# A change to a kernel

A Trainium2 kernel in raw Bass. Each change is traced through the code before it is run; then its result is given, and at the end why.

## The inputs

From the reference program:

~~~python
kernel_name = 'mk_metaformer_d4_conv_nhwc128_r4_2532b5'
~~~

The reference program's inputs, by name, type and shape:

~~~text
x: float32 [1, 128, 128, 32]
L0_conv_ln_in_w: float32 [32]
L0_conv_ln_in_b: float32 [32]
L0_conv_Wga: float32 [32, 32]
L0_conv_bga: float32 [32]
L0_conv_Wla: float32 [32, 32]
L0_conv_bla: float32 [32]
L0_conv_Wgb: float32 [32, 32]
L0_conv_bgb: float32 [32]
L0_conv_Wlb: float32 [32, 32]
L0_conv_blb: float32 [32]
L0_conv_ln_o_w: float32 [32]
L0_conv_ln_o_b: float32 [32]
L0_conv_Wgo: float32 [32, 32]
L0_conv_bgo: float32 [32]
L0_conv_Wlo: float32 [32, 32]
L0_conv_blo: float32 [32]
L0_ffn_gate_w: float32 [16, 32]
L0_ffn_gate_b: float32 [16]
L0_ffn_weight1: float32 [16, 33, 128]
L0_ffn_weight2: float32 [16, 129, 32]
L1_conv_mask: float32 [1, 128, 128]
L1_conv_w_ap: float32 [32, 32]
L1_conv_b_ap: float32 [32]
L1_conv_w_ag: float32 [32, 32]
L1_conv_b_ag: float32 [32]
L1_conv_w_bp: float32 [32, 32]
L1_conv_b_bp: float32 [32]
L1_conv_w_bg: float32 [32, 32]
L1_conv_b_bg: float32 [32]
L1_conv_w_g: float32 [32, 32]
L1_conv_b_g: float32 [32]
L1_conv_w_z: float32 [32, 32]
L1_conv_b_z: float32 [32]
L1_conv_ln_in_w: float32 [32]
L1_conv_ln_in_b: float32 [32]
L1_conv_ln_out_w: float32 [32]
L1_conv_ln_out_b: float32 [32]
L1_ffn_W: float32 [32, 32]
L1_ffn_V: float32 [32, 32]
L1_ffn_gamma: float32 [32]
L1_ffn_beta: float32 [32]
L2_conv_W: float32 [9, 32, 32]
L2_ffn_W: float32 [32, 32]
L2_ffn_V: float32 [32, 32]
L2_ffn_gamma: float32 [32]
L2_ffn_beta: float32 [32]
L3_conv_norm_g: float32 [32]
L3_conv_norm_b: float32 [32]
L3_conv_w1: float32 [32, 64]
L3_conv_b1: float32 [64]
L3_conv_w2: float32 [32, 64]
L3_conv_b2: float32 [64]
L3_conv_wg: float32 [32, 32]
L3_conv_bg: float32 [32]
L3_conv_onorm_g: float32 [32]
L3_conv_onorm_b: float32 [32]
L3_conv_wo: float32 [32, 32]
L3_conv_bo: float32 [32]
L3_ffn_router_w: float32 [32, 8]
L3_ffn_router_b: float32 [8]
L3_ffn_expert_w: float32 [8, 32, 32]
L3_ffn_expert_b: float32 [8, 32]
~~~

## The kernel

This version passes the check below. Parts that the changes do not touch are left out, as marked.

~~~python
from contextlib import ExitStack
import concourse.bass as bass
from concourse import mybir
from concourse.alu_op_type import AluOpType as ALU
F32 = mybir.dt.float32
I32 = mybir.dt.int32
BF16 = mybir.dt.bfloat16
ACT = mybir.ActivationFunctionType
AX = mybir.AxisListType
N = 128
C = 32
G, S = 4, 32
NC = N * C
GC = G * C
BANK = 512
Q = 8
LAG = 2
LOADS = 4
SQ = S // Q
E0, K0, H0 = 16, 8, 128
SEG = N // E0
SEGI = N // SEG
SEGT = SEGI * N
E3 = 8
SLOTS = 4
HALF_ROWS = G * C // 2
TAPS = 9
CHUNK = 16
WARM = 12
ROUNDS = ((CHUNK - WARM, WARM, 0), (0, CHUNK, WARM))
STEPS = WARM + CHUNK
STREAMS = 2
NCH = NC // CHUNK
NS = NCH // STREAMS
NCH_N = N // CHUNK
NS_N = NCH_N // STREAMS
STREAM_ORDER = ((0, 1), (1, 0))
ROWCH = N // CHUNK
ROWS_S = ROWCH // STREAMS
GENERAL_ROUNDS = G * NCH - 1
GENERAL_SCANS = ROWCH - 1
EPS, EPS_C = 1e-5, 1e-6
# ... lines 43 to 49 stand in the diff
FIXED_TOL = 2.0 ** -22
SCAN_TOL = 2.0 * FIXED_TOL
PAR = {}
_at = 0
for _name, _count in (
    [(f"{l}_w", 160) for l in ("L0", "L1", "L3")] + [(f"{l}_wo", 32) for l in ("L0", "L1", "L3")]
    + [(f"{l}_{v}", 1) for l in ("L0", "L1", "L3") for v in ("lnw", "lnb", "low", "lob")]
    + [("gate", E0), ("gate_b", 1), ("conv", TAPS * C)]
    + [(f"{l}_{v}", n) for l in ("R1", "R2") for v, n in (("W", C), ("VT", C), ("gamma", 1), ("beta", 1))]
    + [("router", E3), ("expert", E3 * C)]
):
    PAR[_name] = (_at, _count)
    _at += _count
NPAR = _at
ROW = {}
_at = 0
for _name, _count in ([(f"{l}_b", 160) for l in ("L0", "L1", "L3")] + [(f"{l}_bo", 32) for l in ("L0", "L1", "L3")]
                      + [("router_b", E3), ("expert_b", E3 * C)]):
    ROW[_name] = (_at, _count)
    _at += _count
NROW = _at
class Stage:
    def __init__(self, name, src, dst, scratch, eps, e2):
        self.name, self.s, self.at = name, {}, {}
        self.src, self.dst, self.scratch = src, dst, scratch
        self.eps, self.e2 = eps, e2
        self.ready = None
        self.function = None
        self.banks_free = []
        self.outputs_of = None
        self.wbank = self.wcol = 0
def build(nc, x_d, par_d, row_d, mask_d, w1_d, w2_d, w2l_d, out_d):
    with ExitStack() as ctx:
        def sb(name, shape, dt=F32):
            return ctx.enter_context(nc.sbuf_tensor(name, shape, dt))
        def sem(name):
            return ctx.enter_context(nc.semaphore(name))
        XR = sb("x_rows", [N, NC])
        XC = sb("x_cols", [N, NC])
        Z = sb("z", [N, NC])
        SQR = sb("squares", [N, NC])
        ZT = sb("z_t", [GC, S, N])
        AB = sb("ab", [N, 2 * NC])
        BT = ZT
        GATE = sb("gate", [N, NC])
        SIG = sb("sig", [N, SLOTS, 2 * GC])
        TMP = sb("tmp", [N, 2, 2 * BANK])
        par = sb("par", [GC, NPAR])
        row = sb("row", [1, NROW])
        mask = sb("mask", [N, N])
        stats = sb("stats", [N, 4, N])
        moments = sb("moments", [N, Q, SQ * G, 3])
        ident = sb("ident", [N, N])
        d32 = sb("d32", [N, C])
        d16 = sb("d16", [N, E0])
        e16 = sb("e16", [E0, SEG, E0])
        m4 = sb("m4", [N, G])
        m2 = sb("m2", [N, 2])
        m8 = sb("m8", [N, SEG])
        cent = sb("cent", [GC, GC])
        same32 = sb("same32", [N, G, C])
        same16 = sb("same16", [N, SEG, E0])
        shift = sb("shift", [N, N])
        eps = sb("eps", [N, 4])
        onesf = sb("onesf", [1, N])
        warm_out = sb("warm_out", [1, 32])
        wp = {l: sb(f"wp_{l}", [GC, 2, 5 * C]) for l in TRIS}
        wo = {l: sb(f"wo_{l}", [GC, 2, GC]) for l in TRIS}
        bo = {l: sb(f"bo_{l}", [N, C]) for l in TRIS}
        scaled = {l: sb(f"scaled_{l}", [GC, 5 * C]) for l in TRIS}
        wotmp = {l: sb(f"wotmp_{l}", [GC, GC + C]) for l in TRIS}
        lnb_at = {l: sb(f"lnb_at_{l}", [C, GC]) for l in TRIS}
        last = sb("last", [C, G, C])
        fold = sb("fold", [GC, GC])
        gw = sb("gw", [GC, 2, N])
        PSUM = ctx.enter_context(nc.psum_tensor("psum", [N, 8 * BANK], F32))
        def bank(b, cols=BANK, n=1):
            return PSUM[:, b * BANK:b * BANK + (n - 1) * BANK + cols]
        def blocks(t):
            return t[:, 0:NC].rearrange("p (g s c) -> p g s c", g=G, s=S)
        def pcol(name, rows=GC):
            a, n = PAR[name]
            return par[0:rows, a:a + n]
        def prow(name):
            a, n = ROW[name]
            return row[0:1, a:a + n]
# ... lines 136 to 141 stand in the diff
        const_dve = sem("const_dve")
        const_act = sem("const_act")
        X_LOADED = [[(x_in[q * LOADS // Q], 16 * G)] for q in range(Q)]
        families = {
            "norm": "moments:8 std:8 rstd:8 centred:8 z:8",
            "turn": "zt_ps:8 zt:8",
            "weights": "w_half:4 w_dve:4 w_pe:1",
            "ones": "one:8",
            "tri": "zt_ps:8 zt:8 proj:32 sig:32 gate:32 lin:32 k_ps:8 k_act:4 k_dve:4 kt_ps:8 kt:8"
                   " o_ps:8 o_sq:8 o_sum:8 o_std:8 o_rstd:8 o_rg:8 o_mul:8 xg:8 xb:8 done:8",
            "turn_x": "ps:8 act:4 dve:4",
            "rec": "w_half:2 w_dve:1 w_pe:1 wx_ps:8 wx:8 bn:4 bnc:2 bn_ps:3 std1:1 bnw:5 step_ps:56 step_y0:29 step_y1:29 edge_ps:2"
                   " edge:3 chk:4 chk_ps:1 flag:2 y_ps:8 done:8",
        }
        shared = {}
        def stage(name, kinds, own="", src=None, dst=None, scratch=None, eps=0, e2=0.0):
            L = Stage(name, src, dst, scratch, eps, e2)
            for kind in kinds.split():
                if kind not in shared:
                    shared[kind] = [0, {}]
                    for word in families[kind].split():
                        shared[kind][1][word.split(":")[0]] = sem(f"{kind}_{word.split(':')[0]}")
                before, sems = shared[kind]
                shared[kind][0] += 1
                for word in families[kind].split():
                    key, n = word.split(":")
                    L.s[key], L.at[key] = sems[key], before * int(n)
            for key in own.split():
                L.s[key], L.at[key] = sem(f"{name}_{key}"), 0
            return L
        def wait_all(eng, levels):
            for s, v in levels:
                eng.wait_ge(s, v)
        t0 = stage("L0", "norm weights ones tri", "bt_ps bt_act bt_dve", src=XC, scratch=XR, eps=0, e2=EPS)
        f0 = stage("F0", "norm turn", "w_dve lg_ps lg_act pad best top neg cand_ps cand fin mk_ps mk sel exp esum tot_ps tot w wt_ps"
                   " wt_act wt_dve pool_ps pl plt_ps plt h_ps h o_ps outm_ps outm y_ps done", src=XC, eps=1, e2=0.0)
        t1 = stage("L1", "norm weights ones tri", src=XC, scratch=XR, eps=0, e2=EPS)
        r1 = stage("R1", "norm turn rec", "g_ps g_y0 g_y1 g_edge_ps g_edge g_turned", src=XC, eps=1, e2=0.0)
        v1 = stage("V1", "turn_x", src=XC, dst=XR)
        sc = stage("SC", "norm turn", "pads w_dve w_pool conv row0 row1 kept size chk chk_ps flag g_conv g_row0 g_row1 g_turned"
                   " y_ps done", src=XR, eps=2, e2=0.0)
        v2 = stage("V2", "turn_x", src=XR, dst=XC)
        r2 = stage("R2", "norm turn rec", "g_ps g_y0 g_y1 g_edge_ps g_edge g_turned", src=XC, eps=1, e2=0.0)
        t3 = stage("L3", "norm weights ones tri", src=XC, scratch=XR, eps=0, e2=EPS)
        f3 = stage("F3", "norm ones turn", "w_dve w_pe rank hot rt_ps top diff sg e_ps e_mul e_half e_last e_quart e_sum done", src=XC, eps=1, e2=0.0)
        x_done = lambda L: [(L.s["done"], L.at["done"] + S // 4)]
        x_chunks = lambda L: [[(L.s["done"], L.at["done"] + q + 1)] for q in range(Q)]
        turned = lambda L: [(L.s["act"], L.at["act"] + 4), (L.s["dve"], L.at["dve"] + 4)]
        t0.ready = X_LOADED
        f0.ready = x_chunks(t0)
        t1.ready = [[(f0.s["done"], min(2 * (q % 4) + 2 + SEGI * (q // 4), SEGI // 2))] for q in range(Q)]
        r1.ready = x_chunks(t1)
        v1.ready = x_done(r1)
        sc.ready = [turned(v1)] * Q
        v2.ready = x_done(sc)
        r2.ready = [turned(v2)] * Q
        t3.ready = x_chunks(r2)
        f3.ready = x_chunks(t3)
        for L in (t0, t1, t3, f3):
            L.function = ACT.Sigmoid
        f0.function = ACT.Exp
        f0.outputs_of, r1.outputs_of = t0, t1
        t3.banks_free = x_done(r2)
        f3.early_banks_free = [(t3.s["o_mul"], t3.at["o_mul"] + S // 4 - 2)]
        f3.banks_free = [(t3.s["o_mul"], t3.at["o_mul"] + S // 4)]
        def ln_parts():
            return [stats[:, k, :].rearrange("p (q s g) -> p q s g", q=Q, g=G) for k in (0, 3)]
# ... lines 209 to 214 left out
        LN_STEPS = Q + LAG
        def last_channel(L):
            return C - 1 if "one" in L.s else C
        def ln_dve_step(dve, L, u):
            X4 = by_block(L.src) if L is sc else blocks(L.src).rearrange("p g s c -> p s g c")
            Z4 = by_block(Z)
            STD, RSTD = ln_parts()
            q, before = u, u - 1
            if 0 <= q < Q:
                wait_all(dve, L.ready[q])
                for s in range(SQ):
                    for g in range(0, G, 2):
                        k = s * G + g
                        m = dve.bn_stats(moments[:, q, k:k + 2, :].rearrange("p k m -> p (k m)"),
                                         X4[:, SQ * q + s, g:g + 2, :].rearrange("p g c -> p c g"))
                m.then_inc(L.s["moments"], 1)
            if 0 <= before < Q:
                r, c = slice(SQ * before, SQ * u), last_channel(L)
                dve.wait_ge(L.s["std"], L.at["std"] + before + 1)
                dve.reciprocal(RSTD[:, before], STD[:, before]).then_inc(L.s["rstd"], 1)
                dve.wait_ge(L.s["moments"], L.at["moments"] + before + 1)
                dve.tensor_tensor(Z4[:, r, :, 0:c], X4[:, r, :, 0:c],
                                  ln_moment(before, 1).unsqueeze(3).to_broadcast([N, SQ, G, c]), ALU.subtract)\
                    .then_inc(L.s["centred"], 1)
        def ln_act_step(act, L, u):
            STD, _ = ln_parts()
            q = u
            if 0 <= q < Q:
# ... lines 243 to 245 left out
                if q == Q - 1 and L.function is not None:
                    warm_table(act, L.function)
            q = u - LAG
            if 0 <= q < Q:
                act.wait_ge(L.s["zt_ps"], L.at["zt_ps"] + q + 1)
                dst = ZT[:, 4 * q:4 * q + 4, :]
                if L is sc:
                    dst = RIN[:, :, 4 * q:4 * q + 4].rearrange("p i n -> p n i")
                if L is r1 or L is r2:
                    dst = ZTIME[:, :, 4 * q:4 * q + 4].rearrange("p n s -> p s n")
                act.activation(dst, bank(q % 2).rearrange("p (s n) -> p s n", s=4), ACT.Copy).then_inc(L.s["zt"], 1)
        def ln_pool_step(pool, L, u):
            q = u - 1
            if 0 <= q < Q:
# ... lines 260 to 267 left out
        def ln_dve(dve, L):
            for u in range(LN_STEPS):
                ln_dve_step(dve, L, u)
        def ln_act(act, L):
            warm_table(act, ACT.Sqrt)
            act.wait_ge(const_pool, POOL_CONSTS)
            for u in range(LN_STEPS):
                ln_act_step(act, L, u)
        def ln_pool(pool, L):
            for u in range(LN_STEPS):
# ... lines 278 to 285 left out
        def turn_pe(pe, L, b, src, ps="zt_ps", act="zt_act", dve="zt_dve"):
# ... lines 287 to 291 left out
        def turn_copy(eng, L, b, dst, done, ps="zt_ps"):
# ... lines 293 to 298 left out
        def wait_output_read(pe, L, b):
            T = L.outputs_of
            if T is not None and b % 2 == 0 and b < 6:
# ... lines 302 to 348 left out
            dve.tensor_scalar(fold[:, :].rearrange("p (g c) -> p g c", g=G), m4[:, :].unsqueeze(2).to_broadcast(g_c),
                              d32[:, C - 1:C], -1.0, ALU.mult, ALU.mult).then_inc(const_dve, 1)
            dve.wait_ge(const_dve, 10)
            dve.tensor_tensor(fold[:, :], fold[:, :], ident[:, :], ALU.add).then_inc(const_dve, 1)
            dve.tensor_tensor(m2[:, :], m4[:, 0:2], m4[:, 2:4], ALU.add).then_inc(const_dve, 1)
        def fold_biases(pe, out, w, b, lnb_at=None, w0=None):
            pe.matmul(out, fold[:, :], w, start=True, stop=False)
            if lnb_at is not None:
                pe.matmul(out, lnb_at, w0, start=False, stop=False)
            return pe.matmul(out, last[0:1, :, :], b, start=False, stop=True)
        def by_groups(w, k):
            shape = [GC, k, G, C]
            return w.rearrange("p (k c) -> p k c", k=k).unsqueeze(2).to_broadcast(shape), \
                m4[:, :].unsqueeze(1).unsqueeze(3).to_broadcast(shape)
        TRI_W = 4
        def tri_weights1_dve(dve, L):
            l, sm = L.name, L.s["w_half"]
            dve.tensor_scalar(scaled[l][:, :], pcol(f"{l}_w"), pcol(f"{l}_lnw"), None, ALU.mult).then_inc(sm, 1)
            dve.tensor_scalar(wotmp[l][:, GC:], pcol(f"{l}_wo"), pcol(f"{l}_low"), None, ALU.mult).then_inc(sm, 1)
            dve.tensor_scalar(lnb_at[l][:, :], last[:, :, :].rearrange("p g c -> p (g c)"), pcol(f"{l}_lnb", C), None,
                              ALU.mult).then_inc(sm, 1)
            dve.wait_ge(sm, L.at["w_half"] + 2)
            dve.tensor_tensor(wotmp[l][:, 0:GC].rearrange("p (g c) -> p g c", g=G),
                              wotmp[l][:, GC:].unsqueeze(1).to_broadcast([GC, G, C]),
                              m4[:, :].unsqueeze(2).to_broadcast([GC, G, C]), ALU.mult).then_inc(sm, 1)
        def tri_weights2_dve(dve, L):
            l, sm = L.name, L.s["w_dve"]
            dve.wait_ge(L.s["w_pe"], L.at["w_pe"] + 1)
            dve.wait_ge(const_dve, DVE_CONSTS)
            dve.tensor_tensor(wp[l][:, :, :], bank(L.wbank)[:, 0:5 * C].unsqueeze(1).to_broadcast([GC, 2, 5 * C]),
                              m2[:, :].unsqueeze(2).to_broadcast([GC, 2, 5 * C]), ALU.mult).then_inc(sm, 1)
            dve.tensor_copy(bo[l][:, :], bank(L.wbank)[:, 160:192]).then_inc(sm, 1)
            dve.tensor_copy(wo[l][:, 0, :], bank(L.wbank)[:, 192:320]).then_inc(sm, 1)
            dve.tensor_copy(wo[l][:, 1, :], cent[:, :]).then_inc(sm, 1)
        def tri_weights_pe(pe, L):
            l = L.name
            pe.wait_ge(const_dve, DVE_CONSTS)
            pe.wait_ge(L.s["w_half"], L.at["w_half"] + TRI_W)
            pe.matmul(bank(L.wbank)[:, 160:192], pcol(f"{l}_lob", C).to_broadcast([C, N]), pcol(f"{l}_wo", C),
                      start=True, stop=False)
            pe.matmul(bank(L.wbank)[:, 160:192], onesf[:, :], prow(f"{l}_bo"), start=False, stop=True)
            pe.matmul(bank(L.wbank)[:, 192:320], cent[:, :], wotmp[l][:, 0:GC], start=True, stop=True)
            fold_biases(pe, bank(L.wbank)[:, 0:5 * C], scaled[l][:, :], prow(f"{l}_b"), lnb_at[l][:, :], pcol(f"{l}_w", C))\
                .then_inc(L.s["w_pe"], 1)
        TRI_LN = 5
        KB = [2, 3, 4, 5]
        def slot_bank(s):
            return 2 * ((s + 1) % SLOTS)
        def slot(s):
            o = slot_bank(s) * BANK
            return PSUM[:, o:o + 2 * BANK].rearrange("p (h f) -> p h f", h=2)[:, :, 0:2 * 5 * C]\
                .rearrange("p h (g w) -> p h g w", g=2)
        def tri_pe(pe, L):
            l = L.name
            def project(s):
                pe.wait_ge(L.s["zt"], L.at["zt"] + (s // 4 + 1 if s < SLOTS - 1 else S // 4))
                if s >= SLOTS:
                    pe.wait_ge(L.s["lin"], L.at["lin"] + s - SLOTS + 1)
                for h in range(2):
                    rows = slice(h * HALF_ROWS, (h + 1) * HALF_ROWS)
                    m = pe.matmul(bank(slot_bank(s) + h, 2 * 5 * C), ZT[rows, s, :], wp[l][rows, :, :],
                                  start=True, stop=True)
                m.then_inc(L.s["proj"], 1)
            ahead = 4 if L.banks_free else 2
            for b in range(S // 4):
                turn_z_pe(pe, L, b)
                if b == ahead:
                    pe.wait_ge(L.s["w_dve"], L.at["w_dve"] + TRI_W)
                    wait_all(pe, L.banks_free)
                if ahead <= b < ahead + SLOTS - 1:
                    project(b - ahead)
            for s in range(SLOTS - 1, S):
                project(s)
            pe.wait_ge(L.s["lin"], L.at["lin"] + S)
            pe.wait_ge(L.s["zt"], L.at["zt"] + S // 4)
            lhs, rhs = ABt[:, 1], ABt[:, 0]
            if L is t0:
                lhs, rhs = BT, ABt[:, 0]
                for b in range(C // 4):
                    turn_pe(pe, L, b, lambda c: ABt[:, 1, c, :], "bt_ps", "bt_act", "bt_dve")
            for b in range(C // 4):
                if L is t0:
                    pe.wait_ge(L.s["bt_dve" if b % 2 else "bt_act"], L.at["bt_dve" if b % 2 else "bt_act"] + b // 2 + 1)
                if b >= 4:
                    pe.wait_ge(L.s["k_dve" if b % 2 else "k_act"], L.at["k_dve" if b % 2 else "k_act"] + b // 2 - 1)
                for k in range(4):
                    c = 4 * b + k
                    m = pe.matmul(bank(KB[b % 4])[:, k * N:(k + 1) * N], lhs[:, c, :], rhs[:, c, :],
                                  start=True, stop=True)
                m.then_inc(L.s["k_ps"], 1)
            def out_project(b):
                pe.wait_ge(L.s["kt"], L.at["kt"] + b + 1)
                if b >= 3:
                    pe.wait_ge(L.s["o_mul"], L.at["o_mul"] + b - 2)
                for k in range(4):
                    for h in range(2):
                        rows = slice(h * HALF_ROWS, (h + 1) * HALF_ROWS)
                        m = pe.matmul(o_bank(b)[:, h, k, :, :], ZT[rows, 4 * b + k, :], wo[l][rows, :, rows],
                                      start=True, stop=True)
                m.then_inc(L.s["o_ps"], 1)
            pe.wait_ge(L.s["k_act"], L.at["k_act"] + 4)
            pe.wait_ge(L.s["k_dve"], L.at["k_dve"] + 4)
            for b in range(S // 4):
                if b >= 2:
                    pe.wait_ge(L.s["kt"], L.at["kt"] + b - 1)
                for k in range(4):
                    m = pe.transpose(bank(b % 2)[:, k * N:(k + 1) * N], block_of(Z)(4 * b + k), ident[:, :])
                m.then_inc(L.s["kt_ps"], 1)
                if b >= 1:
                    out_project(b - 1)
            out_project(S // 4 - 1)
        def o_bank(b):
            o = (2 + 2 * (b % 3)) * BANK
            return PSUM[:, o:o + 2 * BANK].rearrange("p (h s w f) -> p h s w f", h=2, s=4, w=2)
        def k_copy(eng, L, b):
            eng.wait_ge(L.s["k_ps"], L.at["k_ps"] + b + 1)
            out = Z[:, :].rearrange("p (s g c) -> p c g s", g=G, c=C)[:, 4 * b:4 * b + 4]
            src = bank(KB[b % 4]).rearrange("p (c g s) -> p c g s", c=4, g=G)
            if b % 2:
                eng.tensor_copy(out, src).then_inc(L.s["k_dve"], 1)
            else:
                eng.activation(out, src, ACT.Copy).then_inc(L.s["k_act"], 1)
        def tri_act(act, L, after):
            for s in range(S):
                act.wait_ge(L.s["proj"], L.at["proj"] + s + 1)
                act.activation(GATE[:, s * GC:(s + 1) * GC].rearrange("p (h g c) -> p h g c", h=2, g=2),
                               slot(s)[:, :, :, 4 * C:], ACT.Sigmoid).then_inc(L.s["gate"], 1)
                if s >= SLOTS:
                    act.wait_ge(L.s["lin"], L.at["lin"] + s - SLOTS + 1)
                act.activation(SIG[:, s % SLOTS, :].rearrange("p (h g w) -> p h g w", h=2, g=2),
                               slot(s)[:, :, :, 0:2 * C], ACT.Sigmoid).then_inc(L.s["sig"], 1)
            if L is t0:
# ... lines 481 to 493 left out
            for t in range(TRI_LN + LN_STEPS if after else S // 4 + 2):
# ... lines 495 to 524 left out
        def tri_dve(dve, L, after, between={}):
            for s in range(S):
# ... lines 527 to 530 left out
                if L is t1:
# ... lines 532 to 535 left out
            if L is t0:
# ... lines 537 to 556 left out
            for t in range(TRI_LN + LN_STEPS if after else S // 4 + 4):
# ... lines 558 to 563 left out
                if after:
                    ln_dve_step(dve, after, t - TRI_LN)
        def tri_pool(pool, L, after):
# ... lines 567 to 573 left out
            for t in range(TRI_LN + LN_STEPS if after else S // 4 + 4):
# ... lines 575 to 629 left out
        def f0_pe(pe):
# ... lines 631 to 642 left out
            tri_weights_pe(pe, t1)
# ... lines 644 to 723 left out
        def f0_dve(dve):
# ... lines 725 to 794 left out
            for b in range(SEGI // 2):
# ... lines 796 to 801 left out
                if b % 2:
                    ln_dve_step(dve, t1, b // 2)
            for u in range(SEGI // 4, LN_STEPS):
                ln_dve_step(dve, t1, u)
# ... lines 806 to 816 left out
        for L in (r1, r2):
# ... lines 818 to 935 left out
        def rec_pool(pool, L):
            pool.wait_ge(L.s["z"], L.at["z"] + Q)
# ... lines 938 to 944 left out
        def rec_dve(dve, L, after):
# ... lines 946 to 953 left out
            dve.tensor_tensor(mv[:, 2:3], mv[:, 0:1], bank(6, 1), ALU.subtract).then_inc(L.s["bn"], 1)
            dve.wait_ge(L.s["bn"], L.at["bn"] + 2)
            dve.tensor_tensor(mv[:, 3:4], mv[:, 2:3], mv[:, 2:3], ALU.mult).then_inc(L.s["bn"], 1)
            dve.wait_ge(L.s["bn"], L.at["bn"] + 3)
            dve.tensor_tensor(mv[:, 4:5], mv[:, 3:4], mv[:, 1:2], ALU.add).then_inc(L.s["bn"], 1)
            dve.wait_ge(L.s["bn_ps"], L.at["bn_ps"] + 2)
            dve.tensor_copy(mv[:, 5:6], bank(7, 1)).then_inc(L.s["bnc"], 1)
            dve.wait_ge(L.s["std1"], L.at["std1"] + 1)
            dve.reciprocal(mv[:, 7:8], mv[:, 6:7]).then_inc(L.s["bnw"], 1)
            dve.wait_ge(L.s["bnw"], L.at["bnw"] + 1)
            dve.tensor_tensor(mv[:, 8:9], mv[:, 7:8], pcol(f"{L.name}_gamma"), ALU.mult).then_inc(L.s["bnw"], 1)
            dve.wait_ge(L.s["bnw"], L.at["bnw"] + 2)
            dve.tensor_tensor(mv[:, 11:12], bank(6, 1), mv[:, 8:9], ALU.mult).then_inc(L.s["bnc"], 1)
            dve.wait_ge(L.s["bnc"], L.at["bnc"] + 2)
            dve.tensor_tensor(mv[:, 9:10], pcol(f"{L.name}_beta"), mv[:, 11:12], ALU.subtract).then_inc(L.s["bnw"], 1)
            dve.tensor_scalar(W["wbn"][:, :], W["wbd"][:, :], mv[:, 8:9], None, ALU.mult).then_inc(L.s["bnw"], 1)
            dve.wait_ge(L.s["bn_ps"], L.at["bn_ps"] + 3)
            dve.tensor_copy(W["wbnt"][:, :], bank(6, GC)).then_inc(L.s["bnw"], 1)
            dve.wait_ge(L.s["edge_ps"], L.at["edge_ps"] + 1)
            dve.tensor_copy(Y[:, 0, 0:1], bank(4, 1)).then_inc(L.s["edge"], 1)
            dve.tensor_copy(Y[:, 0, 1:], Y[:, N, 0:S - 1]).then_inc(L.s["edge"], 1)
            dve.tensor_copy(old[:, :, :], inner).then_inc(L.s["edge"], 1)
            for h in range(STREAMS):
                dve.wait_ge(L.s[f"step_y{h}"], L.at[f"step_y{h}"] + STEPS + 1)
            dve.wait_ge(L.s["edge"], L.at["edge"] + 3)
            dve.tensor_tensor(moved[:, 1:, :], inner, old[:, :, :], ALU.subtract).then_inc(L.s["chk"], 1)
            dve.tensor_tensor(moved[:, 0, 1:], Y[:, N, 0:S - 1], Y[:, 0, 1:], ALU.subtract).then_inc(L.s["chk"], 1)
            dve.wait_ge(L.s["edge_ps"], L.at["edge_ps"] + 2)
            dve.tensor_tensor(moved[:, 0, 0:1], bank(0, 1), Y[:, 0, 0:1], ALU.subtract).then_inc(L.s["chk"], 1)
            dve.wait_ge(L.s["chk"], L.at["chk"] + 3)
            dve.tensor_reduce(mv[:, 10:11], moved[:, :, :].rearrange("p b s -> p (b s)"), AX.X, ALU.max,
                              apply_absolute_value=True).then_inc(L.s["chk"], 1)
            set_flag(dve, L, bank(1)[0:1, 0:GC], FIXED_TOL)
            for h in range(STREAMS):
                dve.engine_nop().then_inc(L.s[f"g_y{h}"], 1)
            dve.wait_ge(L.s["flag"], L.at["flag"] + 2)
            differs = dve.value_load(flag_i[0:1, 0:1], min_val=0, max_val=1)
            with dve.If(differs != 0):
                with dve.Fori(0, GENERAL_ROUNDS) as r:
                    dve.wait_ge(L.s["g_edge_ps"], L.at["g_edge_ps"] + r + 1)
                    dve.tensor_copy(Y[:, 0, 0:1], bank(4, 1)).then_inc(L.s["g_edge"], 1)
                    dve.tensor_copy(Y[:, 0, 1:], Y[:, N, 0:S - 1]).then_inc(L.s["g_edge"], 1)
                dve.wait_ge(L.s["g_turned"], L.at["g_turned"] + 1)
            X4 = blocks(XC)
            for b in range(1 + LN_STEPS if after else S // 4):
                if b < S // 4:
                    dve.wait_ge(L.s["y_ps"], L.at["y_ps"] + b + 1)
                    x = X4[:, :, 4 * b:4 * b + 4, :].rearrange("p g s c -> p s g c")
                    dve.tensor_tensor(x, x, bank(4 + b % 4).rearrange("p (s g c) -> p s g c", s=4, g=G), ALU.add)\
                        .then_inc(L.s["done"], 1)
                if after:
                    ln_dve_step(dve, after, b - 1)
        NB = N // G
        ROWB = NB + 2
        RIN = GATE[:, :].rearrange("p (i n) -> p i n", i=N)
        SCN = AB[:, 0:(N + 1) * ROWB].rearrange("p (i n) -> p i n", n=ROWB)
        ends = SCN[:, 0:N:CHUNK, 1:1 + NB]
        kept = TMP[:, 0, 0:ROWCH * NB].rearrange("p (k n) -> p k n", n=NB)
        differ = TMP[:, 1, 0:ROWCH * NB]
        toep = sb("toep", [GC, 3, G, C])
# ... lines 1014 to 1020 stand in the diff
                    for mo in range(G):
                        tap = TAPS // 2 + G * (b - 1) + m - mo
                        if 0 <= tap < TAPS:
                            pool.tensor_copy(toep[m * C:(m + 1) * C, b, mo, :],
                                             par[m * C:(m + 1) * C, a + tap * C:a + (tap + 1) * C])\
                                .then_inc(sc.s["w_pool"], 1)
            pool.wait_ge(sc.s["w_pool"], SCAN_COPIES)
        def scan_rows(t, off, h):
            return t[:, bass.ds(off + h * ROWS_S * CHUNK, ROWS_S, CHUNK), :]
        def scan_pool(pool):
            L = sc
            pool.wait_ge(L.s["z"], L.at["z"] + Q)
            pool.memset(SCN[:, 0, :], 0.0).then_inc(L.s["pads"], 1)
            pool.memset(SCN[:, 1:, 0:ROWB:ROWB - 1], 0.0).then_inc(L.s["pads"], 1)
            pool.wait_ge(L.s["zt"], L.at["zt"] + NB // 4)
            for h in range(STREAMS):
                pool.tensor_copy(scan_rows(SCN[:, :, 1:1 + NB], CHUNK - WARM, h), scan_rows(RIN, CHUNK - WARM - 1, h))\
                    .then_inc(L.s[f"row{h}"], 1)
        def scan_pe(pe):
            L = sc
            turn_all_z_pe(pe, L)
            pe.wait_ge(L.s["pads"], L.at["pads"] + 2)
            pe.wait_ge(L.s["w_pool"], L.at["w_pool"] + SCAN_COPIES)
            def turn_rows(b):
                for n in range(4 * b, 4 * b + 4):
                    m = pe.transpose(bank(4 + b % 4)[:, n % 4 * N:(n % 4 + 1) * N], SCN[:, 1:, 1 + n], ident[:, :])
                return m
            def step(off, h):
                for b in range(3):
                    m = pe.matmul(bank(2 + h, ROWS_S * NB), toep[:, b, :, :], scan_rows(SCN[:, :, b:b + NB], off, h),
                                  start=(b == 0), stop=(b == 2))
                return m
            for r, (first, steps, before) in enumerate(ROUNDS):
                if r >= 1:
                    for h in range(STREAMS):
                        pe.wait_ge(L.s[f"row{h}"], L.at[f"row{h}"] + before + 1)
                    pe.wait_ge(L.s["kept"], L.at["kept"] + 1)
                for k in range(steps):
                    for h in range(STREAMS):
                        pe.wait_ge(L.s[f"row{h}"], L.at[f"row{h}"] + before + k + 1)
                        step(first + k, h).then_inc(L.s["conv"], 1)
            for h in range(STREAMS):
                pe.wait_ge(L.s[f"row{h}"], L.at[f"row{h}"] + STEPS + 1)
            turn_rows(0).then_inc(L.s["y_ps"], 1)
            turn_rows(1).then_inc(L.s["y_ps"], 1)
            pe.wait_ge(L.s["size"], L.at["size"] + 2)
            pe.matmul(bank(1)[0:1, 0:GC], mv[:, 11:12], ident[:, :], start=True, stop=False)
            pe.wait_ge(L.s["chk"], L.at["chk"] + 2)
            pe.matmul(bank(1)[0:1, 0:GC], mv[:, 10:11], ident[:, :], start=False, stop=True).then_inc(L.s["chk_ps"], 1)
            turn_rows(2).then_inc(L.s["y_ps"], 1)
            turn_rows(3).then_inc(L.s["y_ps"], 1)
            pe.wait_ge(L.s["flag"], L.at["flag"] + 2)
            differs = pe.value_load(flag_i[0:1, 0:1], min_val=0, max_val=1)
            with pe.If(differs != 0):
                with pe.Fori(0, GENERAL_SCANS) as r:
                    with pe.Fori(0, CHUNK // 2) as pair:
                        for k in range(2):
                            for h in range(STREAMS):
                                if k == h == 0:
                                    pe.wait_ge(L.s["g_row1"], r * CHUNK + (L.at["g_row1"] + 1))
# ... lines 1081 to 1090 left out
        def scan_dve(dve):
# ... lines 1092 to 1098 left out
            for h in range(STREAMS):
                dve.wait_ge(L.s[f"row{h}"], L.at[f"row{h}"] + 1)
            for r, (first, steps, before) in enumerate(ROUNDS):
# ... lines 1102 to 1106 left out
                for k in range(steps):
                    for h in range(STREAMS):
                        dve.wait_ge(L.s["conv"], L.at["conv"] + 2 * (before + k) + h + 1)
                        row_step(first + k, h).then_inc(L.s[f"row{h}"], 1)
# ... lines 1111 to 1171 left out
        def f3_weights_pe(pe):
            a, b = PAR["router"][0], ROW["router_b"][0]
            fold_biases(pe, bank(f3.wbank)[:, 0:F3_COLS], par[:, a:a + F3_COLS], row[0:1, b:b + F3_COLS])\
                .then_inc(f3.s["w_pe"], 1)
        def f3_pe(pe):
# ... lines 1177 to 1192 left out
            wait_all(pe, L.banks_free)
# ... lines 1194 to 1261 left out
            dve.wait_ge(L.s["hot"], L.at["hot"] + 1)
            then(dve.tensor_tensor(RT[4], RT[5], RT[3], ALU.add))
            wts = RT[4].rearrange("p (s g) e -> p s e g", g=G)
            def weigh(s):
                dve.wait_ge(L.s["e_ps"], L.at["e_ps"] + s + 1)
                if s >= 4:
                    dve.wait_ge(L.s["e_half"], L.at["e_half"] + s - 3)
                dve.tensor_tensor(WEIGHED[:, s % 4, :].rearrange("p (e g c) -> p e g c", e=E3, g=G), f3_out(s),
                                  wts[:, s].unsqueeze(3).to_broadcast([N, E3, G, C]), ALU.mult).then_inc(L.s["e_mul"], 1)
            def add_pair(j):
                dve.wait_ge(L.s["e_sum"], L.at["e_sum"] + j + 1)
                dve.tensor_tensor(pair_x(j), pair_x(j), bank(6 + j % 2, 2 * GC).rearrange("p (s g c) -> p s g c", s=2, g=G),
                                  ALU.add).then_inc(L.s["done"], 1)
            for j in range(EPAIRS):
                weigh(2 * j)
                weigh(2 * j + 1)
                if j >= SUM_LAG:
                    add_pair(j - SUM_LAG)
            dve.wait_ge(L.s["e_mul"], L.at["e_mul"] + S)
            half_sum(dve, S - 1, "e_last")
            dve.wait_ge(L.s["e_last"], L.at["e_last"] + 1)
            quarter_sum(dve, EPAIRS - 1, "e_last")
            for j in range(EPAIRS - SUM_LAG, EPAIRS):
                add_pair(j)
        def pair_x(j):
            return blocks(XC)[:, :, 2 * j:2 * j + 2, :].rearrange("p g s c -> p s g c")
        def half_sum(eng, s, done="e_half"):
            halves = WEIGHED[:, s % 4, :].rearrange("p (a e f) -> p a e f", a=2, f=GC)
            eng.tensor_tensor(HALVES[:, s // 2 % 4, :, s % 2, :], halves[:, 0], halves[:, 1], ALU.add)\
                .then_inc(f3.s[done], 1)
        def quarter_sum(eng, j, done="e_quart"):
            halves = HALVES[:, j % 4, :, 1, :]
            eng.tensor_tensor(halves[:, 0:2], halves[:, 0:2], halves[:, 2:4], ALU.add).then_inc(f3.s[done], 1)
        def f3_pool(pool):
            L = f3
            pool.wait_ge(L.s["sg"], L.at["sg"] + 1)
            pool.tensor_tensor(RT[5], RT[1], W1S.unsqueeze(2).to_broadcast([N, N, E3]), ALU.mult).then_inc(L.s["hot"], 1)
            for s in range(S - 1):
                pool.wait_ge(L.s["e_mul"], L.at["e_mul"] + s + 1)
                if s >= 8:
                    pool.wait_ge(L.s["e_sum"], L.at["e_sum"] + s // 2 - 3)
                half_sum(pool, s)
                if s % 2:
                    pool.wait_ge(L.s["e_half"], L.at["e_half"] + s + 1)
                    quarter_sum(pool, s // 2)
        for L, b, col in ((t0, 2, 0), (t1, 0, 0), (t3, 1, 0), (f3, 4, 0), (r1, 5, 0), (r2, 5, GC)):
            L.wbank, L.wcol = b, col
        def later_weights_pe(pe):
            tri_weights_pe(pe, t3)
            f3_weights_pe(pe)
            rec_weights_pe(pe, r1)
            rec_weights_pe(pe, r2)
        def later_weights_dve(dve):
            tri_weights2_dve(dve, t1)
            tri_weights2_dve(dve, t3)
            f3_weights_dve(dve)
            rec_weights2_dve(dve, r1)
            rec_weights2_dve(dve, r2)
        block = ctx.enter_context(nc.Block())
        @block.sync
# ... lines 1322 to 1330 stand in the diff
            sp.dma_start(mask[:, :], mask_d).then_inc(par_in, 16)
            sp.dma_start(w1[:, :, :], w1_d).then_inc(par_in, 16)
            sp.dma_start(w2[:, :, :], w2_d).then_inc(par_in, 16)
            sp.dma_start(w2l[:, :], w2l_d).then_inc(par_in, 16)
            out4 = out_d.rearrange("(g s) j c -> j g s c", g=G)
            for b in range(S // 4):
                sp.wait_ge(f3.s["done"], f3.at["done"] + 2 * b + 2)
                for g in range(G):
                    sp.dma_start(out4[:, g, 4 * b:4 * b + 4, :], XC4[:, g, 4 * b:4 * b + 4, :]).then_inc(out_stored, 16)
            sp.wait_ge(out_stored, 16 * G * (S // 4))
        @block.gpsimd
        def _(pool):
            consts_pool(pool)
            f3_weights_pool(pool)
            ln_pool(pool, t0)
            scan_weights_pool(pool)
            tri_pool(pool, t0, f0)
            f0_pool(pool)
            ln_pool(pool, t1)
            tri_pool(pool, t1, r1)
            rec_pool(pool, r1)
            ln_pool(pool, sc)
            scan_pool(pool)
            ln_pool(pool, r2)
            rec_pool(pool, r2)
            ln_pool(pool, t3)
            tri_pool(pool, t3, f3)
# ... lines 1358 to 1363 stand in the diff
            ln_act(act, t1)
            tri_act(act, t1, r1)
            rec_act(act, r1)
            turn_x_copy(act, v1, 0)
            ln_act(act, sc)
            turn_x_copy(act, v2, 0)
            ln_act(act, r2)
            rec_act(act, r2)
            ln_act(act, t3)
            tri_act(act, t3, f3)
            f3_act(act)
# ... lines 1375 to 1387 stand in the diff
            f0_dve(dve)
            tri_dve(dve, t1, r1)
            rec_dve(dve, r1, None)
            turn_x_copy(dve, v1, 1)
            ln_dve(dve, sc)
            scan_dve(dve)
            turn_x_copy(dve, v2, 1)
            ln_dve(dve, r2)
            rec_dve(dve, r2, t3)
            tri_dve(dve, t3, f3)
            f3_dve(dve)
        @block.tensor
        def _(pe):
            pe.wait_ge(par_first, PAR_FIRST)
            tri_weights_pe(pe, t0)
            tri_pe(pe, t0)
            f0_pe(pe)
            tri_pe(pe, t1)
            rec_pe(pe, r1)
            turn_x_pe(pe, v1)
            scan_pe(pe)
            turn_x_pe(pe, v2)
            rec_pe(pe, r2)
            tri_pe(pe, t3)
            f3_pe(pe)
def packed(inputs, np):
    def col(a, rows=N):
        a = np.asarray(a).reshape(-1, 1)
        return np.tile(a, (rows // a.shape[0], 1))
    def mat(a):
        return np.tile(np.asarray(a), (G, 1))
    L0, L1, L3, F0, F3 = "L0_conv_", "L1_conv_", "L3_conv_", "L0_ffn_", "L3_ffn_"
    i = inputs
    parts = [mat(np.concatenate([i[L0 + n] for n in ("Wga", "Wgb", "Wla", "Wlb", "Wgo")], 1)),
             mat(np.concatenate([i[L1 + n] for n in ("w_ag", "w_bg", "w_ap", "w_bp", "w_g")], 1)),
             mat(np.concatenate([i[L3 + n] for n in ("w2", "w1", "wg")], 1)),
             mat(i[L0 + "Wlo"]), mat(i[L1 + "w_z"]), mat(i[L3 + "wo"])]
    for p, names in ((L0, ("ln_in_w", "ln_in_b", "ln_o_w", "ln_o_b")), (L1, ("ln_in_w", "ln_in_b", "ln_out_w", "ln_out_b")),
                     (L3, ("norm_g", "norm_b", "onorm_g", "onorm_b"))):
        parts += [col(i[p + n]) for n in names]
    parts += [mat(np.asarray(i[F0 + "gate_w"]).T), col(i[F0 + "gate_b"]),
              mat(np.asarray(i["L2_conv_W"]).transpose(1, 0, 2).reshape(C, TAPS * C))]
    for p in ("L1_ffn_", "L2_ffn_"):
        parts += [mat(i[p + "W"]), mat(np.asarray(i[p + "V"]).T), col(i[p + "gamma"]), col(i[p + "beta"])]
    parts += [mat(i[F3 + "router_w"]), mat(np.asarray(i[F3 + "expert_w"]).transpose(1, 0, 2).reshape(C, E3 * C))]
    par = np.concatenate(parts, 1)
    rows = [i[L0 + n] for n in ("bga", "bgb", "bla", "blb", "bgo")]
    rows += [i[L1 + n] for n in ("b_ag", "b_bg", "b_ap", "b_bp", "b_g")]
    rows += [i[L3 + n] for n in ("b2", "b1", "bg")] + [i[L0 + "blo"], i[L1 + "b_z"], i[L3 + "bo"]]
    rows += [i[F3 + "router_b"], np.asarray(i[F3 + "expert_b"]).reshape(-1)]
    row = np.concatenate([np.asarray(r) for r in rows])[None, :]
    return {
        "x": np.asarray(i["x"]).reshape(N, N, C),
        "par": par,
        "row": row,
        "mask": np.asarray(i[L1 + "mask"])[0].T,
        "w1": np.asarray(i[F0 + "weight1"]).transpose(1, 0, 2),
        "w2": np.asarray(i[F0 + "weight2"])[:, 0:H0].transpose(1, 0, 2),
        "w2l": np.asarray(i[F0 + "weight2"])[:, H0].T,
    }
def kernel(**inputs):
    import numpy as _np
    import concourse.bacc as _bacc
    from concourse.bass_utils import run_bass_kernel_spmd as _run
    nc = _bacc.Bacc("TRN2", target_bir_lowering=False, num_devices=1)
    arrays, args = {}, []
    for name, a in packed(inputs, _np).items():
        a = _np.ascontiguousarray(a)
        arrays[f"in_{name}_dram"] = a
        args.append(nc.dram_tensor(f"in_{name}_dram", a.shape, mybir.dt.from_np(a.dtype), kind="ExternalInput").ap())
    out = nc.dram_tensor("out_0_dram", (N, N, C), F32, kind="ExternalOutput").ap()
    build(nc, *args, out)
    r = _run(nc, [arrays], core_ids=[0])
    return r.results[0]["out_0_dram"].reshape(1, N, N, C)
~~~

## The check

Each version is built for the chip and then run in the instruction-level simulator with its race detector on. The run must end, and the outputs must be finite and agree with the reference within bounds. A version can fail by a data race, a semaphore race, a deadlock, NaN or inf, wrong values, a read of memory that it has not written, or a refusal by the build. The simulator fills memory that was never written with NaN and refuses most reads of bytes that still belong to an earlier tile.

## Change 1, to the kernel above

~~~diff
--- before.py
+++ after.py
@@ -43,7 +43,8 @@
 TRIS = ("L0", "L1", "L3")
 POOL_CONSTS = 11
 DVE_CONSTS = 12
-PAR_FIRST = 16 * 2
+PAR_FIRST = 16 * 3
+PAR_REST = 16 * 2
 PAR_LOADS = 16 * 4
 SCAN_COPIES = 36
 FAR = 1.0e30
@@ -136,6 +137,7 @@
         ABt = AB[:, :].rearrange("p (a c n) -> p a c n", a=2, c=C)
         x_in = [sem(f"x_in{q}") for q in range(LOADS)]
         par_first = sem("par_first")
+        par_rest = sem("par_rest")
         par_in = sem("par_in")
         out_stored = sem("out_stored")
         const_pool = sem("const_pool")
@@ -1014,7 +1016,7 @@
         def scan_weights_pool(pool):
             pool.memset(toep[:, :, :, :], 0.0).then_inc(sc.s["w_dve"], 1)
             pool.wait_ge(sc.s["w_dve"], sc.at["w_dve"] + 1)
-            pool.wait_ge(par_first, PAR_FIRST)
+            pool.wait_ge(par_rest, PAR_REST)
             a = PAR["conv"][0]
             for m in range(G):
                 for b in range(3):
@@ -1322,9 +1324,6 @@
         def _(sp):
             XC4, D4 = blocks(XC), x_d.rearrange("(g s) j c -> j g s c", g=G)
             for q in range(LOADS):
-                if q == 1:
-                    sp.dma_start(par[:, :], par_d).then_inc(par_first, 16)
-                    sp.dma_start(row[:, :], row_d).then_inc(par_first, 16)
                 r = slice(q * S // LOADS, (q + 1) * S // LOADS)
                 for g in range(G):
                     sp.dma_start(XC4[:, g, r, :], D4[:, g, r, :]).then_inc(x_in[q], 16)
@@ -1358,6 +1357,13 @@
             f3_pool(pool)
         @block.scalar
         def _(act):
+            a, b = PAR["L1_w"][0], PAR["L0_wo"][0]
+            c = PAR["conv"][0]
+            act.dma_start(par[:, 0:a], par_d[:, 0:a]).then_inc(par_first, 16)
+            act.dma_start(par[:, b:c], par_d[:, b:c]).then_inc(par_first, 16)
+            act.dma_start(row[:, :], row_d).then_inc(par_first, 16)
+            act.dma_start(par[:, a:b], par_d[:, a:b]).then_inc(par_rest, 16)
+            act.dma_start(par[:, c:], par_d[:, c:]).then_inc(par_rest, 16)
             ln_act(act, t0)
             tri_act(act, t0, f0)
             f0_act(act)
@@ -1375,13 +1381,14 @@
         @block.vector
         def _(dve):
             consts_dve(dve)
-            ln_dve_step(dve, t0, 0)
-            dve.wait_ge(par_first, PAR_FIRST)
-            tri_weights1_dve(dve, t0)
-            for u in range(1, LN_STEPS):
+            for u in range(LN_STEPS):
                 ln_dve_step(dve, t0, u)
-                if u == 1:
+                if u == 2:
+                    dve.wait_ge(par_first, PAR_FIRST)
+                    tri_weights1_dve(dve, t0)
+                if u == Q - 1:
                     tri_weights2_dve(dve, t0)
+            dve.wait_ge(par_rest, PAR_REST)
             tri_dve(dve, t0, f0, {
                 4: lambda dve: tri_weights1_dve(dve, t1), 8: lambda dve: tri_weights1_dve(dve, t3), 12: lambda dve: rec_weights1_dve(dve, r1),
                 16: lambda dve: rec_weights1_dve(dve, r2), 20: f0_weights_dve})
~~~

### Trace

1. The diff, hunk by hunk.
 - Constants: `PAR_FIRST` goes from 32 to 48, and `PAR_REST` = 32 is new.
 - New semaphore `par_rest`.
 - `scan_weights_pool` waits on `par_rest` instead of `par_first`.
 - The SP queue loses the loads of `par` and `row`.
 - The ACT queue gains five DMAs before `ln_act(act, t0)`: three add 16 each to `par_first`, two to `par_rest`. They touch `par` in column slices, and `row`.
 - The DVE block moves `tri_weights1_dve(dve, t0)` from after step 0 to after step 2, and `tri_weights2_dve(dve, t0)` from after step 1 to after step 7 (`Q - 1`). It adds a wait on `par_rest` before `tri_dve`.

2. Column slices. Do they cover `par` without overlap? `PAR` places L0_w at 0, L1_w at 160, L3_w at 320, the three `_wo` from 480 to 576, twelve vectors from 576 to 588, gate 588 to 604, gate_b at 604 and conv from 605. So a = 160, b = 480, c = 605. First group: [0,160) and [480,605). Rest: [160,480) and [605,NPAR). The union is whole and disjoint, and the shapes match on both sides.

3. Counts. Three DMAs at 16 give 48 = `PAR_FIRST`, and two give 32 = `PAR_REST`. Each wait is for the total of its semaphore. The Trainium skill's DMA page says only the full count means all data has landed, and that DMAs sharing a semaphore can fill an intermediate count; a wait on the full total is safe from that. ACT is a legal issuer (HWDGE).

4. Readers of the first group. `tri_weights1_dve(t0)` reads L0_w, L0_lnw, L0_wo, L0_low and L0_lnb, all in [0,160) or [480,605), after `dve.wait_ge(par_first, PAR_FIRST)`. PE keeps `pe.wait_ge(par_first, PAR_FIRST)` and then reads L0_lob, L0_wo, L0_w and `row`. All are covered.

5. Readers of the rest. Pool copies conv taps after `par_rest`. DVE reads the t1, t3 and rec weights inside `tri_dve`, after the new wait. PE's `tri_weights_pe(pe, t1)` waits on `w_half`, which DVE raises only after that wait, so L1_w is ordered through DVE. The body of `f3_weights_pool`, which precedes `scan_weights_pool`, is left out; whether it reads `par` cannot be seen, and nothing is rested on it.

6. Weight preparation, first part. Does moving `tri_weights1_dve` to after step 2 block anything? DVE steps 0 to 2 wait for `x_in` chunks, and for `std` up to 2 (step 2, `before` = 1). ACT gives std 1 and 2 in its steps u = 0 and 1, before any wait on `zt_ps`, since `q = u - LAG` is negative there. PE meanwhile waits for `w_half` ≥ 4 in `tri_weights_pe`. At ACT u = 2 the copy of q = 0 waits `zt_ps` ≥ 1, which needs PE beyond its weights; DVE reaches `tri_weights1_dve` needing only std 2. No cycle here. PE then issues the weight matmuls and raises `w_pe` to 1.

7. Weight preparation, second part. `tri_weights2_dve` now comes after `ln_dve_step(dve, t0, 7)`. It alone raises the t0 part of `w_dve` by four. Who needs it? In `tri_pe`, `ahead = 4 if L.banks_free else 2`. For t0, `banks_free` stays `[]` from `Stage`; only t3 and f3 get one. So ahead = 2.

8. PE by hand for t0, `L.at` all 0.
 - b = 0: `turn_z_pe`, giving zt_ps 1.
 - b = 1: giving zt_ps 2.
 - b = 2: giving zt_ps 3, and then `pe.wait_ge(L.s["w_dve"], L.at["w_dve"] + TRI_W)`, that is w_dve ≥ 4.
 The family declares `zt_ps:8` over eight turns, and ACT waits for q + 1, so a turn is worth one. PE cannot issue turn 3 until DVE has run `tri_weights2_dve`.

9. ACT by hand, `ln_act_step`. With q = u it makes the standard deviation of chunk u (those three lines are left out; `std:8` and DVE's wait for `before + 1` fix one increment per chunk). Then, with q = u - 2, it waits `zt_ps` ≥ q + 1.
 - u = 2: std 3, waits zt_ps ≥ 1, met.
 - u = 3: std 4, waits zt_ps ≥ 2, met.
 - u = 4: std 5, waits zt_ps ≥ 3, met by PE's b = 2.
 - u = 5: std 6, then waits zt_ps ≥ 4. PE stands at step 8, so ACT stops here. Chunk 6's standard deviation belongs to u = 6, later in ACT's own program.

10. DVE by hand.
 - u = 5: `before` = 4, waits std ≥ 5, met.
 - u = 6: `before` = 5, waits std ≥ 6, met by ACT u = 5.
 - u = 7: bn_stats of chunk 7, then `before` = 6 and `dve.wait_ge(L.s["std"], L.at["std"] + before + 1)`, std ≥ 7. ACT produces that at u = 6, which it cannot reach.
 `tri_weights2_dve` follows this step, so it is never reached.

11. Can another increment break the ring? `w_dve` of the "weights" family is raised in `tri_weights2_dve`; its t1 and t3 calls are in `later_weights_dve`, behind t0 on DVE. The `sc`, `f0` and `f3` `w_dve` semaphores are their own. `zt_ps` for t1 and later stages comes from PE after t0; `std` comes from ACT. In the earlier version `tri_weights2_dve` ran after step 1, needing only std 1, so the ring did not exist.

12. Weighing. The DMA split and its waits close in steps 2 to 5. The fault is the ring: PE holds for w_dve 4 from DVE, DVE holds for std 7 from ACT, ACT holds for zt_ps 4 from PE. It involves only in-order queues and fixed counts, so it holds on every schedule and does not depend on timing. The forecast is a deadlock in the first stage, before any output is stored.

Verdict before the run: it deadlocks (chance of passing: 3 in 100).

### Result

The version deadlocked.

~~~text
DeadlockException: Deadlock detected!
simulate(): machine quiescent with 24 timeline(s) still parked — deadlock:
  core 0 I-165: parked on SemWait { wait: SyncWait { sync_type: semaphore, id: 114, ant_name: Some("norm_centred"), wait_mode: sem_ge_imm, wait_value: Some(7), wait_reg: None }, receive_overhead_ns: 35 }
  core 0 I-2126: parked on SemWait { wait: SyncWait { sync_type: semaphore, id: 112, ant_name: Some("norm_std"), wait_mode: sem_ge_imm, wait_value: Some(7), wait_reg: None }, receive_overhead_ns: 7 }
  core 0 I-4160: parked on SemWait { wait: SyncWait { sync_type: semaphore, id: 117, ant_name: Some("weights_w_dve"), wait_mode: sem_ge_imm, wait_value: Some(4), wait_reg: None }, receive_overhead_ns: 12 }
  core 0 I-73: parked on SemWait { wait: SyncWait { sync_type: semaphore, id: 244, ant_name: Some("F3_done"), wait_mode: sem_ge_imm, wait_value: Some(2), wait_reg: None }, receive_overhead_ns: 0 }
[cut]
~~~

## Trying a fix

Steps 8 to 10 found this ring. PE's `weights_w_dve` 4 is step 8, and DVE's `norm_std` 7 is step 10. ACT's row for step 9 is not in the cut message. Weights must precede DVE step 7; `u == 3` stays late without holding PE's turn 3.

~~~diff
--- before.py
+++ after.py
@@ -1387,5 +1387,5 @@
                     dve.wait_ge(par_first, PAR_FIRST)
                     tri_weights1_dve(dve, t0)
-                if u == Q - 1:
+                if u == 3:
                     tri_weights2_dve(dve, t0)
             dve.wait_ge(par_rest, PAR_REST)
~~~

At `u == 3` DVE has needed only std 3, which ACT raises at u = 2 after zt_ps 1. `w_pe` needs only the first weights, made after step 2. So `w_dve` reaches 4 before PE's missing turn is needed, and the ring opens. Bank 2 is still read before `project` writes it. The left-out `f3_weights_pool` may read late columns of `par` without `par_rest`; that remains the main risk. Chance of passing: 80 in 100.

The patched version passed the check.

The run confirms that the version ends with checked outputs and no reported race, the one the forecast feared in left-out `f3_weights_pool` included; no chip ran it. The patch cures the ring and gives up four steps of delay. "Raises at u = 2 after zt_ps 1" is false: step 9 puts std 3 before that wait.

## Why change 1 failed

The deciding rule is from the code: counted waits on in-order queues that form a cycle never end, whatever the timing. Before the change the call ran after DVE step 1, which needs only std 1, so PE's hold was released without ACT's later copies. A chip would hang too: the Trainium skill's debugging page lists unsatisfiable semaphore waits as a cause of hangs.

The trace in hindsight. Step 10 decided it, on the PE stop found in step 8 and the ACT stop in step 9. Steps 8 and 9 inferred the increments of `turn_z_pe` and of the std lines, which are left out; the parked values of PE and DVE agree with them, while ACT's stop is inferred, its row being cut. Step 11 placed `later_weights_dve` behind t0 without its call being printed. Step 5 left the body of `f3_weights_pool` open: the patched version's pass shows no fault there, though not what the body reads.

To carry over. When a producer call is moved later in one engine's pipelined loop, list the waits it now sits behind, and check that none needs an engine held up by the consumer of that very call.
